# A change to a kernel

A Trainium2 kernel in raw Bass. Each change is traced through the code before it is run; then its result is given, and at the end why.

## The inputs

From the reference program:

~~~python
kernel_name = 'mk_vit_tower_d4_tok_img1024_r4_225faa'
~~~

The reference program's inputs, by name, type and shape:

~~~text
x: float32 [32, 3, 96, 96]
L0_tok_weight: float32 [256, 768]
L0_tok_class_token: float32 [1, 1, 256]
L0_tok_pos_embedding: float32 [1, 1, 256]
L0_attn_Wq: float32 [256, 256]
L0_attn_Wk: float32 [256, 256]
L0_attn_Wv: float32 [256, 256]
L0_attn_u: float32 [16, 16]
L0_attn_v: float32 [16, 16]
L0_attn_Wo: float32 [256, 256]
L0_attn_bo: float32 [256]
L0_ffn_w1: float32 [1024, 256]
L0_ffn_conv_w: float32 [1024, 1, 3]
L0_ffn_conv_b: float32 [1024]
L0_ffn_w2: float32 [256, 1024]
L1_attn_W1: float32 [256, 256]
L1_attn_b1: float32 [256]
L1_attn_W2: float32 [16, 256]
L1_attn_b2: float32 [16]
L1_attn_W3: float32 [16, 256]
L1_attn_b3: float32 [16]
L1_attn_A: float32 [256, 16]
L1_ffn_W1: float32 [4, 256, 1024]
L1_ffn_b1: float32 [4, 1024]
L1_ffn_W2: float32 [4, 1024, 256]
L1_ffn_b2: float32 [4, 256]
L1_ffn_Wu: float32 [256, 1]
L1_ffn_bu: float32 [1]
L2_attn_W_in: float32 [256, 1024]
L2_attn_conv_w: float32 [4, 1, 512]
L2_attn_conv_b: float32 [512]
L2_attn_W_x: float32 [512, 96]
L2_attn_W_dt: float32 [64, 512]
L2_attn_b_dt: float32 [512]
L2_attn_A_log: float32 [512, 16]
L2_attn_D: float32 [512]
L2_attn_W_out: float32 [512, 256]
L2_ffn_router_w: float32 [256, 16]
L2_ffn_gate_w: float32 [16, 256, 256]
L2_ffn_up_w: float32 [16, 256, 256]
L2_ffn_down_w: float32 [16, 256, 256]
L3_attn_w_ln1: float32 [256]
L3_attn_w_ln2: float32 [256]
L3_attn_W_qkvz: float32 [256, 3072]
L3_attn_W_ba: float32 [256, 16]
L3_attn_conv_w: float32 [2048, 4]
L3_attn_dt_bias: float32 [8]
L3_attn_A_log: float32 [8]
L3_attn_gate_norm_w: float32 [128]
L3_attn_W_out: float32 [1024, 256]
L3_attn_W_router: float32 [256, 8]
L3_attn_W_gate_e: float32 [8, 256, 128]
L3_attn_W_up_e: float32 [8, 256, 128]
L3_attn_W_down_e: float32 [8, 128, 256]
L3_ffn_w_ln1: float32 [256]
L3_ffn_Wq: float32 [256, 1024]
L3_ffn_Wkva: float32 [256, 64]
L3_ffn_Wkvb: float32 [32, 512]
L3_ffn_Wo: float32 [1024, 256]
L3_ffn_w_ln2: float32 [256]
L3_ffn_Wgate: float32 [256, 8]
L3_ffn_expert_bias: float32 [8]
L3_ffn_Wg: float32 [8, 256, 128]
L3_ffn_Wu: float32 [8, 256, 128]
L3_ffn_Wd: float32 [8, 128, 256]
L3_ffn_sWg: float32 [1, 256, 128]
L3_ffn_sWu: float32 [1, 256, 128]
L3_ffn_sWd: float32 [1, 128, 256]
~~~

## The kernel

This version passes the check below. Parts that the changes do not touch are left out, as marked.

~~~python
import math
from contextlib import ExitStack
import concourse.bass as bass
import numpy as np
from concourse import mybir
ALU = mybir.AluOpType
ACT = mybir.ActivationFunctionType
F32 = mybir.dt.float32
F32R = mybir.dt.float32r
BF16 = mybir.dt.bfloat16
U32 = mybir.dt.uint32
X = mybir.AxisListType.X
P = 128
B, S, D = 32, 37, 256
G = 3
TT = G * S
NT = 11
T = NT * TT
KC = D // P
NCH = 3
CH = T // NCH
BANK = 512
ROWS = [(0, 96), (96, TT)]
ROUND = 12582912.0
def sems(nc, stack, names):
    made = {n: nc.alloc_semaphore(n) for n in names.split()}
    for sem in made.values():
        nc.gpsimd.nop().then_inc(sem, 1)
    nc.all_engine_barrier()
    stack.callback(lambda: nc.clear_and_free_semaphores(list(made.values())))
    return made
def bufs(nc, stack):
    def sb(name, shape, dt=F32):
        return stack.enter_context(nc.sbuf_tensor(name, shape, dt))
    def ps(name, shape, dt=F32):
        return stack.enter_context(nc.psum_tensor(name, shape, dt))
    return sb, ps
def chain(eng, sem, at=0):
    n = [0]
    def link(ins):
        n[0] += 1
        ins.then_inc(sem, 1)
        eng.wait_ge(sem, at + n[0] + 1)
    link.count = lambda: n[0]
    return link
# ... lines 46 to 49 left out
def norm_transpose(nc, name, h, xT, ident, eps, center, w_dram=None, w_plus=0.0, x_tok=None, turn=True,
                   loads=(), ahead=()):
    with ExitStack() as stack:
        sb, ps = bufs(nc, stack)
# ... lines 54 to 65 left out
        pt = ps(f"{name}_pt", [P, KC * NCH, BANK])
# ... lines 67 to 69 left out
        block = stack.enter_context(nc.Block())
# ... lines 71 to 122 left out
        def _(pool):
            for n, (a, b) in enumerate(halves):
                pool.wait_ge(s["var_ready"], n + 2)
                nc.gpsimd.tensor_tensor(rstd[:, a:b], var[:, a:b], half[:, a:b], ALU.pow).then_inc(s["rstd_ready"], 1)
# ... lines 127 to 163 left out
        sb, ps = bufs(nc, stack)
# ... lines 165 to 177 left out
        add = sb("tok_addend", [TT, NT, D])
# ... lines 179 to 181 left out
        mx = sb("tok_mx", [TT, NT])
# ... lines 183 to 190 left out
        pt = [ps(f"tok_pt{u}", [P, 1024], BF16) for u in range(2)]
        po = [ps(f"tok_po{u}", [P, BANK]) for u in range(2)]
        block = stack.enter_context(nc.Block())
# ... lines 194 to 331 left out
        sb, ps = bufs(nc, stack)
# ... lines 333 to 360 left out
        mx = sb("a_mx", [TT, H])
# ... lines 362 to 369 left out
        block = stack.enter_context(nc.Block())
# ... lines 371 to 621 left out
def stage_ffn0(nc, d, h, xT, ident):
    F = 1024
    FC = F // P
    SP = S + 2
    with ExitStack() as stack:
        sb, ps = bufs(nc, stack)
        x = sb("f_x", [TT, NT, D])
        w1 = sb("f_w1", [P, KC * F])
        w2 = sb("f_w2", [P, FC * D])
# ... lines 631 to 643 left out
        mx = sb("f_mx", [TT, NT])
# ... lines 645 to 657 left out
        pt = ps("f_pt", [P, 4, 2 * BANK], BF16)
        po = ps("f_po", [P, BANK])
# ... lines 660 to 663 left out
        block = stack.enter_context(nc.Block())
# ... lines 665 to 861 left out
GROUPS = [(0, 4), (4, 8), (8, NT)]
# ... lines 863 to 869 left out
        _, ps = bufs(nc, stack)
# ... lines 871 to 876 left out
        block = stack.enter_context(nc.Block())
# ... lines 878 to 889 left out
        def _(dve):
            for m, (a, b) in enumerate(parts):
                dve.wait_ge(s_mm, m + 2)
                nc.vector.tensor_tensor(dst[:, a:b, :],
                                        pp[0:TT, m % NBK, 0:(b - a) * n].rearrange("p (t n) -> p t n", n=n),
                                        bias[:, :].unsqueeze(1).broadcast_to([TT, b - a, n]), ALU.add
                                        ).then_inc(s_done, 1)
def stage_gate1(nc, d, h, xT, ident):
    N = 16
    W = D + 2 * N
    with ExitStack() as stack:
        sb, ps = bufs(nc, stack)
        x = sb("g_x", [TT, NT, D])
        pre = sb("g_pre", [TT, NT, W])
        layer, loads = linear(sb, "gp", d["g_w"], W, d["g_bias"])
# ... lines 905 to 912 left out
        block = stack.enter_context(nc.Block())
        @block.scalar
        def _(act):
            nc.scalar.activation(e[:, :, :], pre[:, :, 0:D], ACT.Abs).then_inc(s["g_abs"], 1)
            act.wait_ge(s["g_abs"], 2)
            nc.scalar.activation(e[:, :, :], e[:, :, :], ACT.Exp, scale=-1.0).then_inc(s["g_exp"], 1)
            act.wait_ge(s["g_exp"], 2)
            nc.scalar.activation(ln[:, :, :], e[:, :, :], ACT.Ln, bias=1.0).then_inc(s["g_ln"], 1)
# ... lines 921 to 938 left out
        block = stack.enter_context(nc.Block())
        @block.scalar
        def _(act):
            for k in range(KC):
                nc.scalar.activation(xh[:, k, :], xT[:, k, :], ACT.Copy).then_inc(s[f"{name}_high"], 1)
        @block.vector
        def _(dve):
            for k in range(KC):
                dve.wait_ge(s[f"{name}_high"], k + 2)
                nc.vector.tensor_tensor(xl[:, k, :], xT[:, k, :], xh[:, k, :].bitcast(F32), ALU.subtract
                                        ).then_inc(s[f"{name}_low"], 1)
# ... lines 950 to 952 left out
def experts(nc, name, w_dram, w0, gates, xh, xl, h, E, U, FC, gated, up_bias=None):
    I = FC * P
    NU = 2 if gated else 1
    UPW = NU * KC * I
    BW = UPW + FC * D
    biases = up_bias is not None
    WC = BW + (D if biases else 0)
    UP = 3 * FC
    NS = 3
    LAG = 1 if FC > 2 else 2
    RB = min(2, (U + 1) // 2)
    with ExitStack() as stack:
        sb, ps = bufs(nc, stack)
# ... lines 966 to 971 left out
        wh = [sb(f"{name}_whb{u}", [P, WC], F32R) for u in range(U)]
        wl = [sb(f"{name}_wlb{u}", [P, WC], F32R) for u in range(U)]
# ... lines 974 to 977 left out
        pu = ps(f"{name}_pu", [P, 2, NU, BANK])
        po = ps(f"{name}_po", [P, 4, BANK])
# ... lines 980 to 983 left out
        block = stack.enter_context(nc.Block())
        L = E // U - 1
        units = [(u, g) for u in range(U) for g in range(3)]
        LEAD = max(1, U // 2)
# ... lines 988 to 1003 left out
            def fetch(i, u):
                r, q = raw(i, u)
                sp.wait_ge(s[f"split{r}"], q + 1)
                sp.dma_start(w[r][:, :], w_dram[span(i * U + u, 1)].rearrange("a p w -> p (a w)")
                             ).then_inc(s[f"w{r}"], 16)
# ... lines 1009 to 1015 left out
        def _(pool):
            with pool.Fori(0, E // U) as i:
                for u in range(U):
                    r, q = raw(i, u)
                    pool.wait_ge(s[f"wh{r}"], q + 2)
                    nc.gpsimd.tensor_tensor(wl[u][:, :], w[r][:, :], wh[u][:, :].bitcast(F32), ALU.subtract
                                            ).then_inc(s[f"split{r}"], 1)
        @block.tensor
        def _(pe):
            def up(i, u, g):
                lo, hi = GROUPS[g]
                N = (hi - lo) * TT
# ... lines 1028 to 1085 left out
        def _(act):
            def weights(i, u):
                r, q = raw(i, u)
                act.wait_ge(s[f"w{r}"], (q + (r > 0)) * 16 + 1)
                act.wait_ge(s[f"used{u}"], i + 1)
                nc.scalar.activation(wh[u][:, :], w[r][:, :], ACT.Copy).then_inc(s[f"wh{r}"], 1)
            def main(i, u, n):
                g, f = divmod(n, FC)
                lo, hi = GROUPS[g]
                N = (hi - lo) * TT
# ... lines 1096 to 1131 left out
        def _(dve):
# ... lines 1133 to 1150 left out
            def unit(i, u, g, before):
                lo, hi = GROUPS[g]
                N = (hi - lo) * TT
# ... lines 1154 to 1182 left out
def stage_ffn1(nc, d, h, xT, ident):
    E = 4
    with ExitStack() as stack:
        sb, ps = bufs(nc, stack)
        layer, loads = linear(sb, "ep", d["e_wu"], 1, d["e_bu"])
# ... lines 1188 to 1194 left out
        with ExitStack() as inner:
            sb2, _ = bufs(nc, inner)
            s = sems(nc, inner, "e_u e_v")
            u = sb2("e_ub", [TT, NT, 1])
# ... lines 1199 to 1209 stand in the diff
            @block.vector
            def _(dve):
                link = chain(dve, s["e_v"])
# ... lines 1213 to 1243 left out
def stage_scan(nc, d, h, xT, ident):
    DI, R, N, K = 512, 64, 16, 4
# ... lines 1246 to 1248 left out
    W = C * CH
    with ExitStack() as stack:
        sb, ps = bufs(nc, stack)
# ... lines 1252 to 1257 left out
        with ExitStack() as inner:
            sb2, ps2 = bufs(nc, inner)
            w_in = sb2("s_w_in", [P, KC, 2 * DI])
# ... lines 1261 to 1279 left out
            def _(sp):
                sp.wait_ge(s["s_dbl"], NCH + 1)
                for t in range(NCH):
                    for m in range(2):
                        sp.dma_start(bc_dram[t, :, m, :], xdbl[R + m * N:R + (m + 1) * N, t * CH:(t + 1) * CH]
                                     ).then_inc(s["s_bc_out"], 16)
                sp.wait_ge(s["s_bc_out"], 6 * 16 + 1)
# ... lines 1287 to 1345 left out
            def _(pool):
                for n in range(2):
                    nc.gpsimd.memset(xp[n][:, :, :], 0.0).then_inc(s["s_edge"], 1)
                for t in range(NCH):
                    pool.wait_ge(s["s_u"], t + 2)
                    lf, ef = (flat2(x[:, t, :, :]) for x in (ln, e))
                    nc.gpsimd.tensor_tensor(lf, lf, ef, ALU.subtract).then_inc(s["s_log"], 1)
# ... lines 1353 to 1405 left out
        with ExitStack() as inner:
            sb2, ps2 = bufs(nc, inner)
            HC, YB, DB = 2, 6, 4
# ... lines 1409 to 1583 left out
    layer, loads = linear(sb, name, w_dram, E, bias_dram)
    iota = sb(f"{name}_iota", [TT, E])
    return layer, iota, loads + [(iota[:, :], iota_dram)]
def top2_gates(nc, name, logits, gates, iota, ident, E, capacity=None):
    with ExitStack() as stack:
        sb, ps = bufs(nc, stack)
        made = sems(nc, stack, " ".join(f"{name}_{k}" for k in "v max exp hot turned cum back m8 idx".split()))
        s = {k[len(name) + 1:]: x for k, x in made.items()}
        mx = sb(f"{name}_mx", [TT, NT])
        p = sb(f"{name}_p", [TT, NT, E])
        m8 = sb(f"{name}_m8b", [TT, NT, 8])
        idx = sb(f"{name}_idxb", [TT, NT, 8], U32)
        pick = sb(f"{name}_pick", [TT, NT, 2])
        hot = sb(f"{name}_hotb", [TT, NT, 2, E])
        hotT = sb(f"{name}_hotT", [2 * E, T])
        cum = sb(f"{name}_cumb", [2 * E, T])
        one = sb(f"{name}_one", [2 * E, T])
        pt = ps(f"{name}_pt", [P, NCH, BANK])
        pb = ps(f"{name}_pb", [P, BANK])
        block = stack.enter_context(nc.Block())
        @block.scalar
        def _(act):
            act.wait_ge(s["max"], 2)
            nc.scalar.activation(p[:, :, :], p[:, :, :], ACT.Exp).then_inc(s["exp"], 1)
# ... lines 1608 to 1622 left out
        def _(dve):
            link = chain(dve, s["v"])
            wide = [TT, NT, E]
# ... lines 1626 to 1651 left out
            else:
# ... lines 1653 to 1659 left out
                nc.vector.scalar_tensor_tensor(cum[:, :], cum[:, :], float(capacity), hotT[:, :], ALU.is_le, ALU.mult
                                               ).then_inc(s["cum"], 1)
# ... lines 1662 to 1664 left out
            for k in range(2):
                last = nc.vector.tensor_tensor(hot[:, :, k, :], hot[:, :, k, :],
                                               w[:, :, k:k + 1].broadcast_to(wide), ALU.mult)
            link(last)
# ... lines 1669 to 1785 stand in the diff
        xh = [sb(f"me_xh{b}", [P, KC, CW], F32R) for b in range(2)]
        xl = [sb(f"me_xl{b}", [P, KC, CW], F32R) for b in range(2)]
        sg = [sb(f"me_sg{b}", [P, CW]) for b in range(4)]
# ... lines 1789 to 1824 stand in the diff
            def high_weights(e):
                if e >= 3:
                    act.wait_ge(s["me_down_mm"], e - 3 + 2)
                act.wait_ge(w_in[e % RB], (e // RB + 1) * 16 + 1)
                nc.scalar.activation(wh[e % 3][:, :], w[e % RB][:, :], ACT.Copy).then_inc(s["me_hi"], 1)
            def high_x(e):
                act.wait_ge(s["me_xt_mm"], e + 2)
# ... lines 1832 to 1834 left out
            def hidden(e, f):
                n = F * e + f
                act.wait_ge(s["me_up_mm"], n + 2)
                if n >= 4:
                    act.wait_ge(s["me_low"], n - 4 + 2)
                nc.scalar.activation(sg[n % 4][:, :], pu[f][:, 0, 0:CW], ACT.Silu).then_inc(s["me_act"], 1)
            def high(e, f):
                n = F * e + f
                act.wait_ge(s["me_prod"], n + 2)
# ... lines 1844 to 1849 stand in the diff
                if e + 2 < E:
                    if e < 0:
# ... lines 1852 to 1855 left out
                    high(e + 1, f)
                if 0 <= e and e + 3 < E:
# ... lines 1858 to 1882 stand in the diff
                                                   ident[0:PASS, 0:PASS])
                last.then_inc(s["me_xt_mm"], 1)
            def up(e, f):
                n = F * e + f
                pe.wait_ge(s["me_split"], e + 2)
                pe.wait_ge(s["me_xl"], e + 2)
# ... lines 1889 to 1897 left out
                        nc.tensor.matmul(dst, w_hi, xl[b][:, k, :], start=False, stop=False)
                        last = nc.tensor.matmul(dst, w_hi, xh[b][:, k, :], start=False, stop=(k == KC - 1))
# ... lines 1900 to 1906 stand in the diff
                        at = UPW + f * D
                        w_hi, w_lo = wh[e % 3][:, at:at + D], wl[e % 3][:, at:at + D]
# ... lines 1909 to 1912 left out
                last.then_inc(s["me_down_mm"], 1)
# ... lines 1914 to 1917 left out
            for e in range(E):
# ... lines 1919 to 1922 left out
                down(e)
                if e + 1 < E:
# ... lines 1925 to 1930 stand in the diff
                                        ALU.subtract).then_inc(s["me_xl"], 1)
            def product(e, f):
                n = F * e + f
                dve.wait_ge(s["me_act"], n + 2)
                nc.vector.tensor_tensor(sg[n % 4][:, :], sg[n % 4][:, :], pu[f][:, 1, 0:CW], ALU.mult
                                        ).then_inc(s["me_prod"], 1)
            def low(e, f):
                n = F * e + f
                dve.wait_ge(s["me_high"], n + 2)
                nc.vector.tensor_tensor(hl[e % 2][:, f, :], sg[n % 4][:, :], hh[e % 2][:, f, :].bitcast(F32),
                                        ALU.subtract).then_inc(s["me_low"], 1)
            def evict(e):
                dve.wait_ge(s["me_down_mm"], e + 2)
                if e >= 2:
# ... lines 1945 to 1951 stand in the diff
                        low_x(0)
                    low_x(e + 2)
# ... lines 1954 to 1956 left out
                if e >= 0:
                    evict(e)
# ... lines 1959 to 1974 stand in the diff
    with ExitStack() as stack:
# ... lines 1976 to 2008 stand in the diff
    CV = 2 * HK + HV
    NB = (B + 1) // NCH
    SP = S + K - 1
    W2 = HK * TT
    with ExitStack() as stack:
        sb, ps = bufs(nc, stack)
        layer, loads = linear(sb, "dp", d["d_w_ba"], 2 * HV, d["d_b_ba"])
# ... lines 2016 to 2096 left out
            def _(pool):
                for u in range(2):
                    nc.gpsimd.memset(xp[u][:, :, :], 0.0).then_inc(s["dc_edge"], 1)
# ... lines 2100 to 2133 left out
            def _(sp):
                sp.dma_start(sel[:, :, :], d["d_sel"]).then_inc(s["dl_in"], 16)
                sp.dma_start(spread[:, :, :], d["d_spread"]).then_inc(s["dl_in"], 16)
            @block.scalar
            def _(act):
                for c in range(8):
                    nc.scalar.activation(sq[:, c, :], mix[:, c, :], ACT.Square).then_inc(s["dl_sq"], 1)
                for t in range(NCH):
                    at = slice(t * CH, (t + 1) * CH)
                    act.wait_ge(s["dl_ss"], t + 2)
                    nc.scalar.activation(root[:, at], ss[:, at], ACT.Sqrt).then_inc(s["dl_root"], 1)
# ... lines 2145 to 2187 left out
        with ExitStack() as inner:
# ... lines 2189 to 2216 left out
            def _(pool):
                pool.wait_ge(s["da_in"], 17)
                for i in range(NT):
                    if i >= 2:
                        pool.wait_ge(s["da_dec_mm"], i)
                    nc.gpsimd.tensor_tensor(gm[i % 2][:, :, :], g[:, i, :].unsqueeze(2).broadcast_to(wide),
                                            m[:, 0:1, :].broadcast_to(wide), ALU.mult).then_inc(s["da_gm"], 1)
# ... lines 2224 to 2252 left out
            def _(act):
                for n in range(NCH):
                    act.wait_ge(s["da_bt_mm"], n + 2)
                    lo, hi = GROUPS[n]
                    src = pd[1][0:HV, n, 0:(hi - lo) * TT] if n < 2 else pk[1][0:HV, 0, 0:(hi - lo) * TT]
# ... lines 2258 to 2265 left out
            def _(dve):
                dve.wait_ge(s["da_in"], 17)
                rep2 = [TT, HK, 2, TT]
                def masked(i):
                    dve.wait_ge(s["da_exp"], i + 2)
                    one = ex[i % 2][:, :, :]
                    nc.vector.tensor_tensor(one, one, m[:, 0:1, :].broadcast_to(wide), ALU.mult
                                            ).then_inc(s["da_mask"], 1)
                def products(i):
                    dve.wait_ge(s["da_mask"], i + 2)
                    dve.wait_ge(s["da_kk_mm"], i + 2)
                    one = ex[i % 2][:, :, :].rearrange("p (c r) x -> p c r x", r=2)
# ... lines 2278 to 2286 left out
                    if i + 1 < NT:
                        masked(i + 1)
        with ExitStack() as inner:
# ... lines 2290 to 2295 stand in the diff
            bb = sb2("di_bb", [P, NG, S])
            block = inner.enter_context(nc.Block())
            split = [x[0:B].rearrange("b h i j -> (b h) (i j)").rearrange("(g p) n -> p g n", g=NG)
# ... lines 2299 to 2305 stand in the diff
                sp.dma_start(split[1], tT[:, :, :, :].rearrange("p g i j -> p g (i j)")).then_inc(s["di_out"], 16)
                sp.dma_start(t_dram[B:B + 1].rearrange("b h i j -> (b h) (i j)"),
# ... lines 2308 to 2310 left out
            def _(pool):
                nc.gpsimd.memset(tT[:, :, :, :], 0.0).then_inc(s["di_zero"], 1)
                nc.gpsimd.memset(mix[:, 0:HV, :], 0.0).then_inc(s["di_zero"], 1)
                pool.wait_ge(s["di_zero"], 3)
            @block.vector
            def _(dve):
                link = chain(dve, s["di_v"])
                dve.wait_ge(s["di_zero"], 2)
# ... lines 2319 to 2326 stand in the diff
                    blocks = [(0, half or i, 0), (half, i, half)][:2 if half else 1]
                    at, ones = 0, []
                    for lo, hi, j in blocks:
                        n = NG * (hi - lo) * (i - j)
                        one = pr[:, at:at + n].rearrange("p (g c j) -> p g c j", g=NG, c=hi - lo)
# ... lines 2332 to 2339 stand in the diff
                                                       X, ALU.add, negate=True)
                    link(last)
        with ExitStack() as inner:
            sb2, ps2 = bufs(nc, inner)
            s = sems(nc, inner, "do_w_in do_gw_in do_v_mm do_vb do_u_mm do_u do_o_mm do_z_mm "
# ... lines 2345 to 2357 left out
            pv, pu, po, pz = (ps2(f"do_p{n}", [P, 2, BANK]) for n in "vuoz")
            block = inner.enter_context(nc.Block())
            wide = [TT, HV, DK]
# ... lines 2361 to 2376 left out
            def _(pool):
                pool.wait_ge(s["do_half"], 2)
                for i in range(NT):
                    pool.wait_ge(s["do_ms"], i + 2)
                    nc.gpsimd.tensor_tensor(ms[:, :], ms[:, :], half[:, :], ALU.pow).then_inc(s["do_r"], 1)
# ... lines 2382 to 2514 left out
        sb, ps = bufs(nc, stack)
        E = 8
        w0, w_load = first_weights(sb, "de", d["d_w_e"])
        layer, iota, loads = router(sb, "dr", d["d_router"], d["m_zero"][:, 0:E], d["m_iota"][:, 0:E], E)
        norm_transpose(nc, "dm", h, xT, ident, 1e-6, False, w_dram=d["d_ln2"], w_plus=1.0, loads=loads + w_load)
        logits = sb("d_logits", [TT, NT, E])
# ... lines 2521 to 2543 left out
    same = a // S == b // S
# ... lines 2545 to 2549 left out
def stage_mla(nc, d, h, xT, ident):
    H, HD, NOPE = 16, 64, 32
    C = H * HD // P
    with ExitStack() as stack:
        sb, ps = bufs(nc, stack)
# ... lines 2555 to 2662 left out
            def _(sp):
                for dst, src in ((wv[:, :], "l_wv"), (wo[:, :, :], "l_wo"), (neg[:, :], "l_neg")):
                    sp.dma_start(dst, d[src]).then_inc(s["la_in"], 16)
            @block.gpsimd
            def _(pool):
                nc.gpsimd.memset(kx[:, :, :, :], 0.0).then_inc(s["la_zero"], 1)
                with pool.Fori(0, NT) as i:
                    pool.wait_ge(s["la_s_mm"], i + 1)
                    nc.gpsimd.tensor_copy(qs[:, :, :], q[:, :, bass.ds(i * TT, TT)]).then_inc(s["la_qs"], 1)
                    pool.wait_ge(s["la_v_mm"], i + 1)
                    nc.gpsimd.tensor_copy(lat[:, :], ckv[0:NOPE, bass.ds(i * TT, TT)]).then_inc(s["la_lat"], 1)
# ... lines 2674 to 2849 left out
        sb, ps = bufs(nc, stack)
        E = 8
        w0, w_load = first_weights(sb, "le", d["l_w_e"])
        ws0, ws_load = first_weights(sb, "ls", d["l_w_s"])
        layer, iota, loads = router(sb, "lr", d["l_router"], d["l_bias"], d["m_iota"][:, 0:E], E)
        norm_transpose(nc, "lm", h, xT, ident, 1e-5, False, w_dram=d["l_ln2"], loads=loads + w_load + ws_load)
        logits = sb("l_logits", [TT, NT, E])
        gates = sb("l_gates", [TT, NT, E])
        one = sb("l_one", [TT, NT, 1])
# ... lines 2859 to 2867 left out
            def _(dve):
                nc.vector.memset(one[:, :, :], 1.0).then_inc(s["l_one_set"], 1)
# ... lines 2870 to 2907 left out
            def _(dve):
                nc.vector.tensor_tensor(h[:, :, :], h[:, :, :], r[:, :, :], ALU.add).then_inc(
                    s[f"{name}_added"], 1)
# ... lines 2911 to 2917 left out
def rep(a, n=TT):
    return np.broadcast_to(a.reshape(1, -1), (n, a.size))
# ... lines 2920 to 2927 left out
    add = np.zeros((B + 1, S, D), f)
# ... lines 2929 to 2935 left out
def build(nc, d, out, stages=None, h0=None):
    with ExitStack() as stack:
        sb, _ = bufs(nc, stack)
# ... lines 2939 to 2956 stand in the diff
                                        base=0, pattern=[[-1, P]], channel_multiplier=1).then_inc(s["start_ident"], 1)
                pool.wait_ge(s["start_ident"], 2)
            if h0 is not None:
                @block.sync
                def _(sp):
                    sp.dma_start(h[:, :, :], h0).then_inc(s["start_h0"], 16)
                    sp.wait_ge(s["start_h0"], 17)
# ... lines 2964 to 2966 left out
        with ExitStack() as s1:
            s = sems(nc, s1, "out_written")
            block = s1.enter_context(nc.Block())
            flat = out.rearrange("b s d -> (b s) d")
# ... lines 2971 to 2992 left out
~~~

## The check

Each version is built for the chip and then run in the instruction-level simulator with its race detector on. The run must end, and the outputs must be finite and agree with the reference within bounds. A version can fail by a data race, a semaphore race, a deadlock, NaN or inf, wrong values, a read of memory that it has not written, or a refusal by the build. The simulator fills memory that was never written with NaN and refuses most reads of bytes that still belong to an earlier tile.

## Change 1, to the kernel above

~~~diff
--- before.py
+++ after.py
@@ -1199,11 +1199,6 @@
             w = sb2("e_w", [TT, NT, 1])
             t = sb2("e_t", [TT, NT, E])
             block = inner.enter_context(nc.Block())
-            @block.sync
-            def _(sp):
-                sp.dma_start(d["xs"][0:16 * SLOTS, :].rearrange("(p n) d -> p n d", p=96),
-                             d["xs_zero"][:, :].unsqueeze(1).broadcast_to([96, SLOTS // 6, D])
-                             ).then_inc(d["xs_zeroed"], 16)
             @block.scalar
             def _(act):
                 nc.scalar.activation(u[:, :, :], z[:, :, :], ACT.Sigmoid).then_inc(s["e_u"], 1)
@@ -1669,117 +1664,47 @@
             link(nc.vector.tensor_tensor(gates[:, :, 0:E], hot[:, :, 0, :], hot[:, :, 1, :], ALU.add))
             if gates.shape[2] > E:
                 link(nc.vector.memset(gates[:, :, E:], 1.0))
+PASS, CAP = 124, max(1, math.ceil(B * S * 2 / 16 * 1.25))
+SLOTS = 384
 def pool_dma_sems(nc, stack, names):
     made = {n: nc.alloc_semaphore(n) for n in names.split()}
     stack.callback(lambda: nc.clear_and_free_semaphores(list(made.values())))
     return made
-SLOTS, PASS, CAP = 384, 124, max(1, math.ceil(B * S * 2 / 16 * 1.25))
-def dispatch(nc, d, x, logits, tables, slot_idx, w2, ident, scattered):
-    E = 16
+def capacity_experts(nc, d, x, xT, layer, tables, w, w_in, w_dram, h, ident):
+    E, F, J = 16, 2, 3
+    I = F * P
+    UPW = 2 * KC * I
+    WC = UPW + F * D
+    CW = J * PASS
+    RB, XB, LEAD = len(w), 4, 4
+    w_r, bias_r, _ = layer
+    iota, base, sel, ranks, token = tables
     with ExitStack() as stack:
         sb, ps = bufs(nc, stack)
-        iota, base, sel, spare = tables
-        s = sems(nc, stack, "mt_v mt_max mt_exp mt_hot mt_turned mt_cum mt_val mt_kept mt_slots mt_m8 mt_idx mt_row")
+        s = sems(nc, stack, "mt_x_out mt_logit_mm mt_v mt_max mt_exp mt_hot mt_turned mt_rank mt_rank_mm mt_ids mt_m8 "
+                            "mt_idx mt_match mt_table_mm mt_table mt_table_turned mt_rows mt_slots mt_spare "
+                            "me_hi me_split me_xt_mm me_xh me_xl me_up_mm me_act me_prod me_high me_low me_down_mm "
+                            "me_y me_zero me_half me_sum me_y_out0 me_y_out1")
+        g = pool_dma_sems(nc, stack, " ".join(f"me_x{b}" for b in range(XB)) + " "
+                          + " ".join(f"me_g{t}" for t in range(NT)))
+        logits = sb("mt_logits", [TT, NT, E])
         mx = sb("mt_mx", [TT, NT])
         p = sb("mt_p", [TT, NT, E])
         m8 = sb("mt_m8b", [TT, NT, 8])
         idx = sb("mt_idxb", [TT, NT, 8], U32)
         pick = sb("mt_pick", [TT, NT, 2])
         hot = sb("mt_hotb", [TT, NT, 2, E])
+        ids = sb("mt_idsb", [TT, NT, 2, E])
         hotT = sb("mt_hotT", [2 * E, T])
         cum = sb("mt_cumb", [2 * E, T])
-        val = sb("mt_valb", [2 * E, T])
-        kept = sb("mt_keptb", [2 * E, T])
         one = sb("mt_one", [2 * E, T])
-        keep = sb("mt_keep", [TT, NT, 2])
-        row = sb("mt_rowb", [TT, NT, 2])
-        row_idx = sb("mt_row_idx", [TT, NT, 2], U32)
-        pt = ps("mt_pt", [P, NCH, BANK])
-        pr = ps("mt_pr", [P, 2, BANK])
-        block = stack.enter_context(nc.Block())
-        @block.scalar
-        def _(act):
-            act.wait_ge(s["mt_max"], 2)
-            nc.scalar.activation(p[:, :, :], p[:, :, :], ACT.Exp).then_inc(s["mt_exp"], 1)
-        @block.tensor
-        def _(pe):
-            pe.wait_ge(s["mt_hot"], 2)
-            for g, (a, b) in enumerate(GROUPS):
-                for t in range(a, b):
-                    last = nc.tensor.transpose(pt[0:2 * E, g, (t - a) * TT:(t - a + 1) * TT],
-                                               hot[:, t, :, :].rearrange("p k e -> p (k e)"), ident[0:TT, 0:TT])
-                last.then_inc(s["mt_turned"], 1)
-            for m, (src, ready) in enumerate(((val, "mt_val"), (kept, "mt_kept"))):
-                pe.wait_ge(s[ready], 2)
-                for t in range(NT):
-                    last = nc.tensor.matmul(pr[0:TT, m, 2 * t:2 * t + 2], src[:, t * TT:(t + 1) * TT], sel[:, :],
-                                            start=True, stop=True)
-                last.then_inc(s["mt_slots"], 1)
-        @block.gpsimd
-        def _(pool):
-            pool.wait_ge(s["mt_row"], 2)
-            pool.wait_ge(d["xs_zeroed"], 17)
-            for t in range(NT):
-                for k in range(2):
-                    nc.gpsimd.indirect_dma_start(
-                        out=d["xs"], out_offset=bass.IndirectOffsetOnAxis(ap=row_idx[:, t, k:k + 1], axis=0),
-                        in_=x[:, t, :], in_offset=None).then_inc(scattered, 16)
-        @block.vector
-        def _(dve):
-            link = chain(dve, s["mt_v"])
-            wide = [TT, NT, E]
-            nc.vector.memset(one[:, :], 1.0)
-            link(nc.vector.tensor_reduce(mx[:, :], logits[:, :, :], X, ALU.max))
-            nc.vector.tensor_tensor(p[:, :, :], logits[:, :, :], mx[:, :].unsqueeze(2).broadcast_to(wide),
-                                    ALU.subtract).then_inc(s["mt_max"], 1)
-            dve.wait_ge(s["mt_exp"], 2)
-            link(nc.vector.tensor_reduce(mx[:, :], p[:, :, :], X, ALU.add))
-            link(nc.vector.reciprocal(mx[:, :], mx[:, :]))
-            link(nc.vector.tensor_tensor(p[:, :, :], p[:, :, :], mx[:, :].unsqueeze(2).broadcast_to(wide), ALU.mult))
-            for t in range(NT):
-                last = nc.vector.max(m8[:, t, :], p[:, t, :])
-            last.then_inc(s["mt_m8"], 1)
-            dve.wait_ge(s["mt_m8"], 2)
-            for t in range(NT):
-                last = nc.vector.max_index(idx[:, t, :], m8[:, t, :], p[:, t, :])
-            last.then_inc(s["mt_idx"], 1)
-            dve.wait_ge(s["mt_idx"], 2)
-            link(nc.vector.tensor_copy(pick[:, :, :], idx[:, :, 0:2]))
-            for k in range(2):
-                last = nc.vector.tensor_tensor(hot[:, :, k, :], pick[:, :, k:k + 1].broadcast_to(wide),
-                                               iota[:, :].unsqueeze(1).broadcast_to(wide), ALU.is_equal)
-            last.then_inc(s["mt_hot"], 1)
-            for g, (a, b) in enumerate(GROUPS):
-                dve.wait_ge(s["mt_turned"], g + 2)
-                last = nc.vector.tensor_copy(hotT[:, a * TT:b * TT], pt[0:2 * E, g, 0:(b - a) * TT])
-            link(last)
-            link(nc.vector.tensor_tensor_scan(cum[:, :], one[:, :], hotT[:, :], 0.0, ALU.mult, ALU.add))
-            link(nc.vector.tensor_scalar(val[:, :], cum[:, :], float(CAP), base[:, :], ALU.min, ALU.add))
-            nc.vector.tensor_tensor(val[:, :], val[:, :], hotT[:, :], ALU.mult).then_inc(s["mt_val"], 1)
-            nc.vector.scalar_tensor_tensor(kept[:, :], cum[:, :], float(CAP), hotT[:, :], ALU.is_le, ALU.mult
-                                           ).then_inc(s["mt_kept"], 1)
-            flat = "p t k -> p (t k)"
-            dve.wait_ge(s["mt_slots"], 3)
-            link(nc.vector.tensor_copy(keep[:, :, :].rearrange(flat), pr[0:TT, 1, 0:2 * NT]))
-            link(nc.vector.tensor_tensor(row[:, :, :].rearrange(flat), pr[0:TT, 0, 0:2 * NT],
-                                         spare[:, :, :].rearrange(flat), ALU.subtract))
-            link(nc.vector.tensor_tensor(row[:, :, :], row[:, :, :], keep[:, :, :], ALU.mult))
-            nc.vector.tensor_tensor(row_idx[:, :, :], row[:, :, :], spare[:, :, :], ALU.add).then_inc(s["mt_row"], 1)
-            nc.vector.tensor_copy(slot_idx[:, :, :].rearrange(flat), pr[0:TT, 0, 0:2 * NT])
-            link(nc.vector.tensor_tensor(w2[:, :, :], m8[:, :, 0:2], keep[:, :, :], ALU.mult))
-def gathered_experts(nc, d, w, w_in, w_dram, slot_idx, w2, h, ident, scattered):
-    E, F, J = 16, 2, 3
-    I = F * P
-    UPW = 2 * KC * I
-    WC = UPW + F * D
-    CW = J * PASS
-    RB, XB = len(w), 4
-    with ExitStack() as stack:
-        sb, ps = bufs(nc, stack)
-        s = sems(nc, stack, "me_hi me_split me_xt_mm me_xh me_xl me_up_mm me_act me_prod me_high me_low me_down_mm "
-                            "me_y me_zero me_half me_sum "
-                 + " ".join(f"me_x{b}" for b in range(XB)) + " me_y_out0 me_y_out1")
-        gathered = pool_dma_sems(nc, stack, " ".join(f"me_g{t}" for t in range(NT)))
+        rank = sb("mt_rankb", [TT, NT, 2])
+        match = sb("mt_matchb", [TT, 2 * NT, CAP])
+        table = sb("mt_tableb", [E, CW])
+        rows = sb("mt_rowsb", [P, J, E], U32)
+        w2 = sb("mt_w2", [TT, NT, 2])
+        slot = sb("mt_slotb", [TT, NT, 2])
+        slot_idx = sb("mt_slot_idx", [TT, NT, 2], U32)
         wh = [sb(f"me_wh{b}", [P, WC], F32R) for b in range(3)]
         wl = [sb(f"me_wl{b}", [P, WC], F32R) for b in range(3)]
         xe = [sb(f"me_xe{b}", [P, J, D]) for b in range(XB)]
@@ -1789,36 +1714,33 @@
         hh = [sb(f"me_hh{b}", [P, F, CW], F32R) for b in range(2)]
         hl = [sb(f"me_hl{b}", [P, F, CW], F32R) for b in range(2)]
         y = [sb(f"me_yb{b}", [P, J, D]) for b in range(2)]
-        yg = sb("me_yg", [TT, NT, 2, D])
+        spent = match[:, :, :].rearrange("p n c -> p (n c)")[:, 0:NT * D].rearrange("p (t n) -> p t n", n=D)
+        yg = [x[:, :, :], spent]
         pt = ps("me_pt", [P, KC, BANK])
         pu = [ps(f"me_pu{f}", [P, 2, BANK]) for f in range(F)]
         po = ps("me_po", [P, 2 * BANK])
+        turned = [pu[0][:, 0, :], pu[0][:, 1, :], pu[1][:, 0, :]]
         block = stack.enter_context(nc.Block())
         def slots(j):
             return slice(j * PASS, (j + 1) * PASS)
         @block.sync
         def _(sp):
-            def rows(e):
-                if e >= XB:
-                    sp.wait_ge(s["me_xt_mm"], e - XB + 2)
-                sp.dma_start(xe[e % XB][:, :, :],
-                             d["xs"][e * SLOTS:(e + 1) * SLOTS, :].rearrange("(p j) n -> p j n", j=J)
-                             ).then_inc(s[f"me_x{e % XB}"], 16)
             def weights(e):
-                sp.wait_ge(s["me_split"], e - RB + 2)
+                if e >= RB:
+                    sp.wait_ge(s["me_split"], e - RB + 2)
                 sp.dma_start(w[e % RB][:, :], w_dram[e]).then_inc(w_in[e % RB], 16)
             def store(e):
                 sp.wait_ge(s["me_y"], e + 2)
                 sp.dma_start(d["ys"][e * SLOTS:(e + 1) * SLOTS, :].rearrange("(p j) n -> p j n", j=J),
                              y[e % 2][:, :, :]).then_inc(s[f"me_y_out{e % 2}"], 16)
-            sp.wait_ge(scattered, NT * 2 * 16)
-            for e in range(XB):
-                rows(e)
+            for lo, hi in ROWS:
+                sp.dma_start(d["xs"].rearrange("(t p) n -> p t n", p=TT)[lo:hi], x[lo:hi, :, :]
+                             ).then_inc(s["mt_x_out"], 16)
+            for e in range(LEAD, RB):
+                weights(e)
             for e in range(E):
                 if e + RB < E:
                     weights(e + RB)
-                if e + XB < E:
-                    rows(e + XB)
                 store(e)
         @block.scalar
         def _(act):
@@ -1844,6 +1766,8 @@
                 if e >= 2:
                     act.wait_ge(s["me_down_mm"], e - 2 + 2)
                 nc.scalar.activation(hh[e % 2][:, f, :], sg[n % 4][:, :], ACT.Copy).then_inc(s["me_high"], 1)
+            act.wait_ge(s["mt_max"], 2)
+            nc.scalar.activation(p[:, :, :], p[:, :, :], ACT.Exp).then_inc(s["mt_exp"], 1)
             for e in range(3):
                 high_weights(e)
             for e in range(-1, E - 1):
@@ -1858,25 +1782,66 @@
                     high_weights(e + 3)
         @block.gpsimd
         def _(pool):
+            nc.gpsimd.memset(table[:, :], 0.0).then_inc(s["me_zero"], 1)
+            nc.gpsimd.memset(rows[96:P, :, :], 0).then_inc(s["me_zero"], 1)
             for b in range(2):
                 nc.gpsimd.memset(y[b][:, :, :], 0.0).then_inc(s["me_zero"], 1)
+            def fetch(e):
+                if e >= XB:
+                    pool.wait_ge(s["me_xt_mm"], e - XB + 2)
+                for j in range(J):
+                    nc.gpsimd.indirect_dma_start(
+                        out=xe[e % XB][:, j, :], out_offset=None, in_=d["xs"],
+                        in_offset=bass.IndirectOffsetOnAxis(ap=rows[:, j, e:e + 1], axis=0)
+                        ).then_inc(g[f"me_x{e % XB}"], 16)
+            pool.wait_ge(s["mt_x_out"], 33)
+            pool.wait_ge(s["mt_rows"], 2)
             for e in range(E):
-                pool.wait_ge(s["me_hi"], e + 2)
-                nc.gpsimd.tensor_tensor(wl[e % 3][:, :], w[e % RB][:, :], wh[e % 3][:, :].bitcast(F32), ALU.subtract
-                                        ).then_inc(s["me_split"], 1)
+                fetch(e)
+            pool.wait_ge(s["mt_slots"], 2)
             for b in range(2):
                 pool.wait_ge(s[f"me_y_out{b}"], E // 2 * 16 + 1)
             for t in range(NT):
                 for k in range(2):
                     nc.gpsimd.indirect_dma_start(
-                        out=yg[:, t, k, :], out_offset=None, in_=d["ys"],
+                        out=yg[k][:, t, :], out_offset=None, in_=d["ys"],
                         in_offset=bass.IndirectOffsetOnAxis(ap=slot_idx[:, t, k:k + 1], axis=0)
-                        ).then_inc(gathered[f"me_g{t}"], 16)
+                        ).then_inc(g[f"me_g{t}"], 16)
         @block.tensor
         def _(pe):
+            for t in range(NT):
+                for k in range(KC):
+                    last = nc.tensor.matmul(po[0:TT, t * E:(t + 1) * E], xT[:, k, t * TT:(t + 1) * TT], w_r[:, k, :],
+                                            start=(k == 0), stop=(k == KC - 1))
+            last.then_inc(s["mt_logit_mm"], 1)
+            pe.wait_ge(s["mt_hot"], 2)
+            for n, (a, b) in enumerate(GROUPS):
+                for t in range(a, b):
+                    last = nc.tensor.transpose(turned[n][0:2 * E, (t - a) * TT:(t - a + 1) * TT],
+                                               hot[:, t, :, :].rearrange("p k e -> p (k e)"), ident[0:TT, 0:TT])
+                last.then_inc(s["mt_turned"], 1)
+            pe.wait_ge(s["mt_rank"], 2)
+            for t in range(NT):
+                last = nc.tensor.matmul(po[0:TT, 2 * t:2 * t + 2], cum[:, t * TT:(t + 1) * TT], sel[:, :],
+                                        start=True, stop=True)
+            last.then_inc(s["mt_rank_mm"], 1)
+            pe.wait_ge(s["mt_ids"], 2)
+            for k in range(2):
+                for t in range(NT):
+                    pe.wait_ge(s["mt_match"], k * NT + t + 2)
+                    last = nc.tensor.matmul(pt[0:E, 0, k * CAP:(k + 1) * CAP], ids[:, t, k, :],
+                                            match[:, k * NT + t, :], start=(t == 0), stop=(t == NT - 1))
+            last.then_inc(s["mt_table_mm"], 1)
+            pe.wait_ge(s["mt_table"], 2)
+            for j in range(J):
+                last = nc.tensor.transpose(pt[0:PASS, 1, j * E:(j + 1) * E], table[:, j:CW:J], ident[0:E, 0:E])
+            last.then_inc(s["mt_table_turned"], 1)
             def turn(e):
-                pe.wait_ge(s[f"me_x{e % XB}"], (e // XB + 1) * 16 + 1)
-                pe.wait_ge(s["me_xl"], e + 1)
+                pe.wait_ge(g[f"me_x{e % XB}"], (e // XB + 1) * J * 16)
+                if e:
+                    pe.wait_ge(s["me_xl"], e + 1)
+                else:
+                    pe.wait_ge(s["mt_rows"], 2)
                 for j in range(J):
                     for k in range(KC):
                         last = nc.tensor.transpose(pt[:, k, slots(j)], xe[e % XB][0:PASS, j, k * P:(k + 1) * P],
@@ -1900,7 +1865,8 @@
                 last.then_inc(s["me_up_mm"], 1)
             def down(e):
                 pe.wait_ge(s["me_low"], F * (e + 1) + 1)
-                pe.wait_ge(s["me_y"], e + 1)
+                if e:
+                    pe.wait_ge(s["me_y"], e + 1)
                 for j in range(J):
                     o = po[0:PASS, j * D:(j + 1) * D]
                     for f in range(F):
@@ -1925,6 +1891,66 @@
                     up(e + 1, 1)
         @block.vector
         def _(dve):
+            link = chain(dve, s["mt_v"])
+            wide = [TT, NT, E]
+            nc.vector.memset(one[:, :], 1.0)
+            dve.wait_ge(s["mt_logit_mm"], 2)
+            link(nc.vector.tensor_tensor(logits[:, :, :], po[0:TT, 0:NT * E].rearrange("p (t n) -> p t n", n=E),
+                                         bias_r[:, :].unsqueeze(1).broadcast_to(wide), ALU.add))
+            link(nc.vector.tensor_reduce(mx[:, :], logits[:, :, :], X, ALU.max))
+            nc.vector.tensor_tensor(p[:, :, :], logits[:, :, :], mx[:, :].unsqueeze(2).broadcast_to(wide),
+                                    ALU.subtract).then_inc(s["mt_max"], 1)
+            dve.wait_ge(s["mt_exp"], 2)
+            link(nc.vector.tensor_reduce(mx[:, :], p[:, :, :], X, ALU.add))
+            link(nc.vector.reciprocal(mx[:, :], mx[:, :]))
+            link(nc.vector.tensor_tensor(p[:, :, :], p[:, :, :], mx[:, :].unsqueeze(2).broadcast_to(wide), ALU.mult))
+            for t in range(NT):
+                last = nc.vector.max(m8[:, t, :], p[:, t, :])
+            last.then_inc(s["mt_m8"], 1)
+            dve.wait_ge(s["mt_m8"], 2)
+            for t in range(NT):
+                last = nc.vector.max_index(idx[:, t, :], m8[:, t, :], p[:, t, :])
+            last.then_inc(s["mt_idx"], 1)
+            dve.wait_ge(s["mt_idx"], 2)
+            link(nc.vector.tensor_copy(pick[:, :, :], idx[:, :, 0:2]))
+            for k in range(2):
+                last = nc.vector.tensor_tensor(hot[:, :, k, :], pick[:, :, k:k + 1].broadcast_to(wide),
+                                               iota[:, :].unsqueeze(1).broadcast_to(wide), ALU.is_equal)
+            last.then_inc(s["mt_hot"], 1)
+            dve.wait_ge(s["mt_hot"], 2)
+            nc.vector.tensor_tensor(ids[:, :, :, :].rearrange("p t k e -> p t (k e)"),
+                                    hot[:, :, :, :].rearrange("p t k e -> p t (k e)"),
+                                    token[:, :].unsqueeze(2).broadcast_to([TT, NT, 2 * E]), ALU.mult
+                                    ).then_inc(s["mt_ids"], 1)
+            link(nc.vector.scalar_tensor_tensor(slot[:, :, :], pick[:, :, :], float(SLOTS),
+                                                base[:, :].unsqueeze(1).broadcast_to([TT, NT, 2]), ALU.mult, ALU.add))
+            for n, (a, b) in enumerate(GROUPS):
+                dve.wait_ge(s["mt_turned"], n + 2)
+                last = nc.vector.tensor_copy(hotT[:, a * TT:b * TT], turned[n][0:2 * E, 0:(b - a) * TT])
+            link(last)
+            link(nc.vector.tensor_tensor_scan(cum[:, :], one[:, :], hotT[:, :], 0.0, ALU.mult, ALU.add))
+            nc.vector.tensor_tensor(cum[:, :], cum[:, :], hotT[:, :], ALU.mult).then_inc(s["mt_rank"], 1)
+            dve.wait_ge(s["mt_rank_mm"], 2)
+            link(nc.vector.tensor_copy(rank[:, :, :].rearrange("p t k -> p (t k)"), po[0:TT, 0:2 * NT]))
+            for k in range(2):
+                for t in range(NT):
+                    nc.vector.tensor_scalar(match[:, k * NT + t, :], ranks[:, :], rank[:, t, k:k + 1], None,
+                                            ALU.is_equal).then_inc(s["mt_match"], 1)
+            dve.wait_ge(s["me_zero"], 5)
+            dve.wait_ge(s["mt_table_mm"], 2)
+            nc.vector.tensor_copy(table[:, 0:2 * CAP], pt[0:E, 0, 0:2 * CAP]).then_inc(s["mt_table"], 1)
+            link(nc.vector.scalar_tensor_tensor(slot[:, :, :], rank[:, :, :], float(CAP), slot[:, :, :], ALU.min,
+                                                ALU.add))
+            nc.vector.tensor_copy(slot_idx[:, :, :], slot[:, :, :]).then_inc(s["mt_slots"], 1)
+            link(nc.vector.scalar_tensor_tensor(w2[:, :, :], rank[:, :, :], float(CAP), m8[:, :, 0:2], ALU.is_le,
+                                                ALU.mult))
+            dve.wait_ge(s["mt_table_turned"], 2)
+            nc.vector.tensor_copy(rows[0:PASS, :, :].rearrange("p j e -> p (j e)"), pt[0:PASS, 1, 0:J * E]
+                                  ).then_inc(s["mt_rows"], 1)
+            def low_weights(e):
+                dve.wait_ge(s["me_hi"], e + 2)
+                nc.vector.tensor_tensor(wl[e % 3][:, :], w[e % RB][:, :], wh[e % 3][:, :].bitcast(F32), ALU.subtract
+                                        ).then_inc(s["me_split"], 1)
             def low_x(e):
                 dve.wait_ge(s["me_xh"], e + 2)
                 nc.vector.tensor_tensor(xl[e % 2][:, :, :], pt[:, :, 0:CW], xh[e % 2][:, :, :].bitcast(F32),
@@ -1945,7 +1971,8 @@
                     dve.wait_ge(s[f"me_y_out{e % 2}"], e // 2 * 16 + 1)
                 nc.vector.tensor_copy(y[e % 2][0:PASS, :, :].rearrange("p j n -> p (j n)"), po[0:PASS, 0:J * D]
                                       ).then_inc(s["me_y"], 1)
-            dve.wait_ge(s["me_zero"], 3)
+            for e in range(3):
+                low_weights(e)
             for e in range(-1, E):
                 if e + 2 < E:
                     if e < 0:
@@ -1959,16 +1986,18 @@
                 if e + 1 < E:
                     product(e + 1, 1)
                     low(e + 1, 1)
+                if 0 <= e and e + 3 < E:
+                    low_weights(e + 3)
             def first(t):
-                dve.wait_ge(gathered[f"me_g{t}"], 32)
-                nc.vector.scalar_tensor_tensor(h[:, t, :], yg[:, t, 0, :], w2[:, t, 0:1], h[:, t, :], ALU.mult, ALU.add
+                dve.wait_ge(g[f"me_g{t}"], 32)
+                nc.vector.scalar_tensor_tensor(h[:, t, :], yg[0][:, t, :], w2[:, t, 0:1], h[:, t, :], ALU.mult, ALU.add
                                                ).then_inc(s["me_half"], 1)
             first(0)
             for t in range(NT):
                 if t + 1 < NT:
                     first(t + 1)
                 dve.wait_ge(s["me_half"], t + 2)
-                nc.vector.scalar_tensor_tensor(h[:, t, :], yg[:, t, 1, :], w2[:, t, 1:2], h[:, t, :], ALU.mult, ALU.add
+                nc.vector.scalar_tensor_tensor(h[:, t, :], yg[1][:, t, :], w2[:, t, 1:2], h[:, t, :], ALU.mult, ALU.add
                                                ).then_inc(s["me_sum"], 1)
 def stage_moe2(nc, d, h, xT, ident):
     E, RB = 16, 8
@@ -1976,33 +2005,28 @@
         sb, _ = bufs(nc, stack)
         layer, loads = linear(sb, "mp", d["m_router"], E, d["m_zero"])
         iota = sb("m_iotab", [TT, E])
-        base = sb("m_baseb", [2 * E, 1])
+        base = sb("m_baseb", [TT, 2])
         sel = sb("m_selb", [2 * E, 2])
-        spare = sb("m_spareb", [TT, NT, 2])
+        ranks = sb("m_ranksb", [TT, CAP])
+        token = sb("m_tokenb", [TT, NT])
         loads += [(iota[:, :], d["m_iota"]), (base[:, :], d["m_base"]), (sel[:, :], d["m_sel"]),
-                  (spare[:, :, :], d["m_spare"])]
+                  (ranks[:, :], d["m_ranks"]), (token[:, :], d["m_token"])]
         w = [sb(f"m_wb{b}", [P, 3 * KC * 2 * P]) for b in range(RB)]
         s = sems(nc, stack, " ".join(f"m_w_in{b}" for b in range(RB)))
-        scattered = pool_dma_sems(nc, stack, "m_scattered")["m_scattered"]
         w_in = [s[f"m_w_in{b}"] for b in range(RB)]
         x = sb("m_x", [TT, NT, D])
         norm_transpose(nc, "mn", h, xT, ident, 1e-5, True, x_tok=x, loads=loads,
-                       ahead=[(w[b][:, :], d["m_w"][b], w_in[b]) for b in range(RB)])
-        logits = sb("m_logits", [TT, NT, E])
-        slot_idx = sb("m_slot_idx", [TT, NT, 2], U32)
-        w2 = sb("m_gate2", [TT, NT, 2])
-        projected(nc, "mp", xT, layer, logits)
-        dispatch(nc, d, x, logits, (iota, base, sel, spare), slot_idx, w2, ident, scattered)
-        gathered_experts(nc, d, w, w_in, d["m_w"], slot_idx, w2, h, ident, scattered)
+                       ahead=[(w[b][:, :], d["m_w"][b], w_in[b]) for b in range(4)])
+        capacity_experts(nc, d, x, xT, layer, (iota, base, sel, ranks, token), w, w_in, d["m_w"], h, ident)
 def layout_moe2(i, o):
+    f = np.float32
     o["m_router"] = cols(i["L2_ffn_router_w"], KC)
-    o["m_zero"] = rep(np.zeros(16, np.float32))
-    o["m_iota"] = rep(np.arange(16, dtype=np.float32))
-    k, e = np.divmod(np.arange(32), 16)
-    o["m_base"] = (e * SLOTS + k * CAP - 1).astype(np.float32)[:, None]
-    o["m_sel"] = (k[:, None] == np.arange(2)).astype(np.float32)
-    p, t, m = np.arange(TT)[:, None, None], np.arange(NT)[None, :, None], np.arange(2)[None, None, :]
-    o["m_spare"] = (16 * SLOTS + (t * TT + p) * 2 + m).astype(np.float32)
+    o["m_zero"] = rep(np.zeros(16, f))
+    o["m_iota"] = rep(np.arange(16, dtype=f))
+    o["m_base"] = rep(np.array([-1, CAP - 1], f))
+    o["m_sel"] = (np.arange(32)[:, None] // 16 == np.arange(2)).astype(f)
+    o["m_ranks"] = rep(np.arange(1, CAP + 1, dtype=f))
+    o["m_token"] = (np.arange(TT)[:, None] + TT * np.arange(NT)[None, :]).astype(f)
     o["m_w"] = np.concatenate([up_cols(i[f"L2_ffn_{n}_w"]) for n in ("gate", "up", "down")], 2)
 def stage_delta(nc, d, h, xT, ident):
     HK, HV, DK, K = 4, 8, 128, 4
@@ -2290,6 +2314,7 @@
             sb2, ps2 = bufs(nc, inner)
             s = sems(nc, inner, "di_in di_b_in di_zero di_v di_out")
             NG = B * HV // P
+            aT = sb2("di_aT", [P, NG, S, S])
             a = sb2("di_a", [P, NG, S, S])
             tT = sb2("di_tT", [P, NG, S, S])
             pr = sb2("di_pr", [P, NG * S * S])
@@ -2299,7 +2324,7 @@
                      for x in (a_dram, t_dram)]
             @block.sync
             def _(sp):
-                sp.dma_start(a[:, :, :, :].rearrange("p g i j -> p g (i j)"), split[0]).then_inc(s["di_in"], 16)
+                sp.dma_start(aT[:, :, :, :].rearrange("p g j i -> p g (j i)"), split[0]).then_inc(s["di_in"], 16)
                 sp.dma_start(bb[:, :, :], b_dram[0:B].rearrange("b h i -> (b h) i").rearrange("(g p) i -> p g i", g=NG)
                              ).then_inc(s["di_in"], 16)
                 sp.wait_ge(s["di_v"], 2 * S + 1)
@@ -2319,8 +2344,8 @@
                 link(nc.vector.memset(tT[:, :, :, :].rearrange("p g i j -> p g (i j)")[:, :, 0:S * S:S + 1], 1.0))
                 dve.wait_ge(s["di_in"], 33)
                 for n in range(NG):
-                    last = nc.vector.tensor_tensor(a[:, n, :, :], a[:, n, :, :],
-                                                   bb[:, n:n + 1, :].broadcast_to([P, S, S]), ALU.mult)
+                    last = nc.vector.tensor_tensor(a[:, n, :, :], aT[:, n, :, :].rearrange("p j i -> p i j"),
+                                                   bb[:, n, :].unsqueeze(2).broadcast_to([P, S, S]), ALU.mult)
                 link(last)
                 for i in range(1, S):
                     half = i // 2 if i >= 16 else 0
@@ -2332,8 +2357,8 @@
                         at += n
                         ones.append(one)
                         last = nc.vector.tensor_tensor(one, tT[:, :, lo:hi, j:i],
-                                                       a[:, :, j:i, i:i + 1].rearrange("p g j a -> p g a j")
-                                                       .broadcast_to([P, NG, hi - lo, i - j]), ALU.mult)
+                                                       a[:, :, i:i + 1, j:i].broadcast_to([P, NG, hi - lo, i - j]),
+                                                       ALU.mult)
                     link(last)
                     for (lo, hi, j), one in zip(blocks, ones):
                         last = nc.vector.tensor_reduce(tT[:, :, lo:hi, i:i + 1].rearrange("p g c a -> p g (c a)"), one,
@@ -2939,18 +2964,14 @@
         h = sb("h", [TT, NT, D])
         xT = sb("xT", [P, KC, T + 1])
         ident = sb("ident", [P, P])
-        xs_zero = sb("xs_zero", [96, D])
-        d["xs"] = nc.dram_tensor("m_xs", (16 * SLOTS + 2 * T, D), F32, kind="Internal").ap()
+        d["xs"] = nc.dram_tensor("m_xs", (T, D), F32, kind="Internal").ap()
         d["ys"] = nc.dram_tensor("m_ys", (16 * SLOTS, D), F32, kind="Internal").ap()
-        d["xs_zero"] = xs_zero
-        d["xs_zeroed"] = sems(nc, stack, "xs_zeroed")["xs_zeroed"]
         with ExitStack() as s0:
             s = sems(nc, s0, "start_zero start_ident start_h0")
             block = s0.enter_context(nc.Block())
             @block.gpsimd
             def _(pool):
                 nc.gpsimd.memset(xT[:, :, T:], 0.0)
-                nc.gpsimd.memset(xs_zero[:, :], 0.0)
                 nc.gpsimd.memset(ident[:, :], 0.0).then_inc(s["start_zero"], 1)
                 pool.wait_ge(s["start_zero"], 2)
                 nc.gpsimd.affine_select(out=ident[:, :], in_=ident[:, :], compare_op=ALU.not_equal, fill=1.0,
~~~

### Trace

1. Hunks in order.
- `stage_ffn1`: the zeroing DMA of `xs` goes, with its increment of `xs_zeroed`.
- `dispatch` and `gathered_experts` merge into `capacity_experts`. New SBUF: `logits ids rank match table rows w2 slot slot_idx`. `pr` is gone. New semaphores `mt_*`; `me_x*` move to `pool_dma_sems`.
- `yg` becomes `[x, spent]`, `spent` aliasing `match`; `turned` aliases `pu` banks.
- SP: stores `x` to `xs` (`mt_x_out`), loads weights 4..7.
- ACT gains the Exp. Pool gains two memsets and `fetch`, and loses the `wl` split.
- PE gains logit, rank and table matmuls in `po` and `pt`; first waits of `turn` and `down` change.
- DVE gains routing and `low_weights`.
- `stage_moe2` and layout: `base`, `ranks`, `token`; `ahead` is 4.
- Delta: new `aT`, transposed indexing of `a`.
- `build`: `xs` is (T, D).

2. Constants. TT=111, T=1221, CAP=ceil(32·37·2/16·1.25)=185, CW=372, WC=1536. `sems` start at 1, `pool_dma_sems` at 0. Removed waits: `xs_zeroed` and `scattered` go with both producers and consumers.

3. PSUM: `pt` 2 banks, `pu` 2+2, `po` 2: 8 of 8. Logits use columns 0:176 of `po`, the table 0:370 of `pt` bank 0, transposes 0:48 of bank 1, `turned` at most 444 columns. All fit in a bank.

4. SBUF per partition, bytes. Outer: `h` 11264, `xT` 9776, `ident` 512, `x` 11264, `w` 8×6144=49152, small tables about 1050. Inner: `wh`+`wl` 36864, `xe` 12288, `xh`+`xl` 11904, `sg` 5952, `hh`+`hl` 11904, `y` 6144, `hotT cum one` 14652, `match` 16280, `hot`+`ids` 2816, `table` 1488, rest about 2750. Total about 206060, near 201 KiB; the Trainium skill page "SBUF — State Buffer" gives about 208 KiB usable. It fits, unless `build` holds more in omitted lines. `spent` needs 2816 of 4070 columns.

5. Accumulation flags. The Trainium skill page "PSUM — Partial Sum Buffer" states that a first matmul clears written-bits for the whole bank but not data. Logit groups (k=0,1 per t) and the two table groups (k=0 fully, then k=1) run one after another, so no open group is cut.

6. `po` bank 0 reuse. Does the rank matmul overwrite logits early? It waits `mt_rank` ≥2, which follows the linked logits add. `down(0)` drops its `me_y` wait: it waits `me_low`, incremented far after `link(tensor_copy(rank, po))`. Ordered.

7. `turned` and `pu`. DVE copies bank n after `mt_turned` n+2 while PE writes bank n+1: different banks. `up(0)` follows PE's wait on `mt_rank`, which follows `link(last)` on the copies.

8. `pt`. DVE reads bank 0 after `mt_table_mm`; PE writes bank 1 after `mt_table`; `turn(0)` writes both after `mt_rows` ≥2, the increment on the last read of bank 1. Closed.

9. Same-engine neighbours on DVE. `ids` reads `hot` after `wait_ge(mt_hot, 2)`. `slot` reads `pick`, linked. `cum*hotT` follows the linked scan. `match` reads `rank` after its link. `slot_idx` follows the linked `slot`; `w2` reads `rank`, `m8`. `one` is memset, then linked ops complete before the scan. `low_weights(e+3)` writes `wl[e%3]` after `me_hi` e+5, which ACT gives only after `me_down_mm` e+2.

10. `me_zero` counts four memsets: 1+4=5, and DVE waits for 5. `table` columns 370, 371 come from the memset; PE reads them after `mt_table`. `rows[96:P]` is zeroed by Pool and rows 0:124 are rewritten by DVE after the wait for 5; `fetch` reads all 128 partitions after `mt_rows`. Every index is written. Does `y` padding stay ordered? `evict(0)` follows the same wait.

11. `xs`. Two DMAs over partitions 0:96 and 96:111 give 33 and cover all 1221 rows; row t·111+p equals `token`. Empty slots hold 0 and fetch row 0. Indices stay below 1221.

12. `me_x`. Three gathers per expert; `turn(0)` waits 48, `turn(4)` 96, `turn(15)` 192 on `me_x3`. Can fetch 4 fill the count for fetch 0? It waits `me_xt_mm` ≥2, after `turn(0)`. Each wait is a full count.

13. Values. Table column c=k·185+rank−1 holds the token. Transpose j takes columns j, j+3, …, so partition p slot j is c=3p+j; `ys` row e·384+3p+j. `slot` = pick·384 + base_k + min(rank,185), with base −1 or 184: the same row. Rank ≥1 as each token hits one expert per k. Maximum 15·384+369=6129 <6144. Dropped tokens get `w2`=0 on finite rows. Token ids up to 1220 pass through fp32 operands, as the older slot values up to 6129 did; each sum has one nonzero term.

14. Aliases. Gathers into `x`: Pool waited `mt_x_out` 33 for the store's read. Gathers into `match`: PE's reads end at `mt_table_mm`, then `mt_table`, `mt_rows`, which Pool waited. DVE's `match` writes precede through `mt_match`. `slot_idx` is covered by `mt_slots`; `w2` by its link.

15. Weights. Buffers 0..3 arrive by `ahead`, 4..7 by SP, each giving 17; ACT waits 17. `weights(8)` waits `me_split` ≥2, reusing `w[0]` after both ACT and DVE read it.

16. Deadlock? ACT: Exp first, needing only `mt_max`, then `high_weights(0..2)`. DVE: `low_weights(0..2)` after routing. Trip e=0 on DVE ends with `low_weights(3)`, needing `high_weights(3)`, which ends ACT's trip 0 after `me_down_mm` 2. `down(0)` needs `me_low` 3, given in trip −1. `up(3)` needs `me_split` 5, given at the end of DVE trip 0, well before. Last: ACT trips stop at 14, `high_weights(15)` at e=12, matched by `low_weights(15)`. SP: `weights(e+8)` needs split e, earlier than `store(e)`. Pool: fetch e needs `turn(e−4)`, independent of Pool's later work. Lines 1852–1855, 1914–1917, 1919–1922 and 1954–1956 are left out. No cycle in the printed lines.

17. Delta. Old: a[j,i]=raw[j,i]·bb[i], read at `a[j:i, i]`. New: a[i,j]=aT[j,i]·bb[i], since `unsqueeze(2)` varies `bb` on the first axis; read at `a[i, j:i]`. Same numbers. `aT` is read after `di_in` 33; `a` is wholly written per n and linked. Growth is 2·37·37·4=10952 bytes; the stage total cannot be formed from printed lines.

18. Operand legality. Pool touches no PSUM; `rows[96:P]` starts on a quadrant; DVE takes one PSUM input each. `ids[:, t, k, :]` is a 111×16 stationary operand. The index AP `rows[:, j, e:e+1]` is one uint32 per partition. `mt_spare` is allocated and unused.

19. Weighing. No certain fault appears. The riskiest new access is the gather into `spent` over `match`, closed by `pool.wait_ge(s["mt_rows"], 2)`. Residual risks, in order: space in either stage at build, an unseen wait in omitted loop lines. The version should pass.

Verdict before the run: it passes the check (chance of passing: 70 in 100).

### Result

The version failed with a data race.

~~~text
RaceCondition: Serialization hazard (Pool instruction with Q7 core 0 writing SBUF partitions 96-111 then Pool instruction with Q7 core 6 writing SBUF partitions 96-111): the earlier instruction is Pool instruction #318 and engine Pool is only synchronized with Pool instructions through #316 when the current instruction issues; two Q7 cores both reading, or both writing, the same 16 SBUF partitions at the same time can corrupt data and hang the Pool engine (seen on trn2 hardware). Make the Pool engine wait for the earlier instruction's completion before it issues the current one.
Earlier instruction:
I-8607 :  PL Memset out=[dt.uint32@mt_rowsb_set+4608:[[48, 32], [1, 48]]] mode=Const constant=0  update:S[me_zero]++1
Current instruction:
I-8608 :  PL Memset out=[dt.float32@me_yb0_set:[[768, 128], [1, 768]]] mode=Const constant=0  update:S[me_zero]++1
~~~

## Trying a fix

The message says that Pool instruction #318, the memset of `rows[96:P, :, :]`, and the next Pool instruction, the memset of `y[0]`, write partitions 96-111 with different Q7 cores, 0 and 6. Cores are counted from the operand's start partition: a start at 96 gives 96-111 to core 0, while a start at 0 gives them to core 6. No wait stands between the two, and Pool is synchronized only through #316. Different target tensors do not help. The change's line `nc.gpsimd.memset(rows[96:P, :, :], 0)` set it off. A repair can supply completion of that memset before `y[0]`. `me_zero` starts at 1 and the first two memsets raise it to 3, so one wait for 3 suffices. The other printed Pool compute operands start at partition 0.

~~~diff
--- before.py
+++ after.py
@@ -1785,4 +1785,5 @@
             nc.gpsimd.memset(table[:, :], 0.0).then_inc(s["me_zero"], 1)
             nc.gpsimd.memset(rows[96:P, :, :], 0).then_inc(s["me_zero"], 1)
+            pool.wait_ge(s["me_zero"], 3)
             for b in range(2):
                 nc.gpsimd.memset(y[b][:, :, :], 0.0).then_inc(s["me_zero"], 1)
~~~

The wait counts exactly the memsets of `table` and `rows`, and the `y` memsets raise `me_zero` only after it, so neither a deadlock nor a semaphore race arises. `table` before `rows` needs nothing: their partitions are disjoint. DVE still waits for all four at 5, and no space is added. What remains is a later fault that the first one hid, such as in the gathers, the aliases of `match` and `pu`, or the transposed delta stage with its larger SBUF need. Chance of passing: 80 in 100.

The patched version passed the check.

The run confirms the cause; the patched version was not run on a chip. The patch cures the fault: `pool.wait_ge(s["me_zero"], 3)` completes the `rows` memset before `y[0]` is issued. It gives up the overlap of the first two memsets with the `y` memsets. Clearing all of `rows` from partition 0 would also do, since VectorE copies into `rows[0:PASS]` only after its wait for 5.

## Why change 1 failed

The deciding rule comes from the message: two Q7 cores must not both read, or both write, the same 16 SBUF partitions at once. Here both write, although the tensors differ. The Trainium skill page "GPSIMD Engine Reference" agrees that consecutive Pool instructions are no barrier between cores.

Before the change the `y` memsets stood in this block without the `rows` memset. Both start at partition 0, so each core keeps its own partitions. The message says that the hazard can corrupt data and hang the Pool engine, and that this was seen on trn2 hardware.

The trace in hindsight. Step 9 checked "Same-engine neighbours on DVE" only; no step did so for the four back-to-back Pool memsets. Step 10 counted them ("1+4=5") and ordered them against their users on other engines, but never against each other. Step 18 closed the line with "`rows[96:P]` starts on a quadrant", which concerns operand legality, not which core writes those partitions.

The unchecked assumption was that Pool instructions on different tensors cannot conflict. Step 19 therefore named the wrong riskiest access, and its "No certain fault appears" and "The version should pass" were false. The patched version, with one more wait, passed with all the lines of change 1 in place, and no second fault appeared.

To carry over. When a change adds or moves a Pool compute instruction, compare the start partition and range of each of its SBUF operands with those of the Pool compute instructions around it, even on other tensors. If two reads, or two writes, cover the same partitions from different start partitions, look for a Pool wait that shows the earlier instruction complete before the later one issues.
